# A change to a kernel

A Trainium2 kernel in raw Bass. Each change is traced through the code before it is run; then its result is given, and at the end why.

## The inputs

From the reference program:

~~~python
kernel_name = 'mk_dlrm_tower_d1_rec_r8_524a89'
~~~

The reference program's inputs, by name, type and shape:

~~~text
dense_ctx: float32 [512, 16]
ids: int32 [512, 39]
tbl_0: float32 [1250, 16]
tbl_1: float32 [1250, 16]
tbl_2: float32 [125000, 16]
tbl_3: float32 [1250, 16]
tbl_4: float32 [1250, 16]
tbl_5: float32 [125000, 16]
tbl_6: float32 [125000, 16]
tbl_7: float32 [12500, 16]
tbl_8: float32 [125000, 16]
tbl_9: float32 [1000, 16]
tbl_10: float32 [1000, 16]
tbl_11: float32 [125000, 16]
tbl_12: float32 [1000, 16]
tbl_13: float32 [1250, 16]
tbl_14: float32 [1000, 16]
tbl_15: float32 [12500, 16]
tbl_16: float32 [1250, 16]
tbl_17: float32 [125000, 16]
tbl_18: float32 [1000, 16]
tbl_19: float32 [12500, 16]
tbl_20: float32 [12500, 16]
tbl_21: float32 [12500, 16]
tbl_22: float32 [1000, 16]
tbl_23: float32 [12500, 16]
tbl_24: float32 [12500, 16]
tbl_25: float32 [1000, 16]
tbl_26: float32 [12500, 16]
tbl_27: float32 [1000, 16]
tbl_28: float32 [125000, 16]
tbl_29: float32 [1000, 16]
tbl_30: float32 [1000, 16]
tbl_31: float32 [1250, 16]
tbl_32: float32 [1000, 16]
tbl_33: float32 [1250, 16]
tbl_34: float32 [12500, 16]
tbl_35: float32 [1250, 16]
tbl_36: float32 [1250, 16]
tbl_37: float32 [1000, 16]
tbl_38: float32 [12500, 16]
W_top1: float32 [400, 512]
b_top1: float32 [512]
W_top2: float32 [512, 256]
b_top2: float32 [256]
W_top3: float32 [256, 1]
L0_rec_w0: float32 [1521, 128]
L0_rec_w1: float32 [4992, 128]
L0_rec_w2: float32 [4992, 128]
L0_rec_b0: float32 [128]
L0_rec_b1: float32 [128]
L0_rec_b2: float32 [128]
~~~

## The kernel

This version passes the check below.

~~~python
import concourse.bass as bass
import numpy as np
from concourse import mybir
from contextlib import ExitStack
FIELDS = 39
EMB = 16
BATCH = 512
UNITS = 128
TOP1, TOP2 = 512, 256
CB = 32
CHUNKS = BATCH // CB
ROWS = CB * EMB
COLS = 128
TILES = ROWS // COLS
GATHERS = 10
SLOT_FIELDS = 128 // CB
LAST_SLOTS = FIELDS * CB - (GATHERS - 1) * 128
OFFSETS = (FIELDS + 1) // 2
PER_TILE = 128 // FIELDS
PAIR_TILES = -(-OFFSETS // PER_TILE)
PAIR_ROWS = PER_TILE * FIELDS
LAST_PAIR_ROWS = (OFFSETS - PER_TILE * (PAIR_TILES - 1)) * FIELDS
PAIR_OFFSETS = list(range(1, OFFSETS)) + [0]
PAIR_GROUPS = [[0, 1], [2, 3], [4, 5], [6]]
NP = len(PAIR_GROUPS)
SCRATCH_FIELDS = FIELDS + 5 * SLOT_FIELDS
DMA_SCRATCH = 4096
PER_BANK = 4
A_BANKS = 4
BANKS = -(-FIELDS // PER_BANK)
D_BANKS = BANKS - A_BANKS
A_FIELDS = A_BANKS * PER_BANK
D_FIELDS = FIELDS - A_FIELDS
A_RING, D_RING = 2, 3
SUMS = 4
PATTERN = ["D", "A", "D", "D", "A", "D", "A", "D", "D", "A"]
JOBS = []
for _it in range(CHUNKS + 1):
    JOBS += [(1, _it, _q) for _q in range(TILES)] if _it < CHUNKS else []
    JOBS += [(2, _it - 1, _q) for _q in range(TILES)] if _it else []
NJ = len(JOBS)
JOB_AT = {j: n for n, j in enumerate(JOBS)}
def step_at(it, q):
    return JOB_AT[(1, it, q) if q < TILES else (2, it - 1, q - TILES)]
FINISHES = [(0, 0, None, None), (0, 1, (1, 1), (1, 16)), (1, 0, (step_at(1, 0), 3), (step_at(1, 1), 3))]
for _it in range(1, CHUNKS + 1):
    if _it >= 2:
        _q = 0 if _it < CHUNKS else TILES
        FINISHES.append((2, _it - 2, (step_at(_it, _q), 3), (step_at(_it, _q + 1), 3)))
    if _it < CHUNKS - 1:
        FINISHES.append((0, _it + 1, (step_at(_it, 3), 3), (step_at(_it, 4), 3)))
    if _it < CHUNKS:
        FINISHES.append((1, _it, (step_at(_it, 4), 3), (step_at(_it, 5), 3)))
FINISHES.append((2, CHUNKS - 1, None, None))
FINISH_NO = {(k, c): f for f, (k, c, _, _) in enumerate(FINISHES)}
NORMS = [([(0, 0)], None, None, None), ([(0, 1)], (2, 0), (2, 0), (2, 4)),
         ([(1, 0)], (step_at(1, 1), 7), (step_at(1, 1), 3), (step_at(1, 2), 2))]
for _it in range(1, CHUNKS + 1):
    _items = [(0, _it + 1)] if _it < CHUNKS - 1 else []
    _items += [(1, _it)] if _it < CHUNKS else []
    _items += [(2, _it - 2)] if _it >= 2 else []
    NORMS.append((_items, (step_at(_it, 5), 7), (step_at(_it, 5), 3), (step_at(_it, 6), 2)))
NORMS.append(([(2, CHUNKS - 1)], None, None, None))
NORM_NO = {item: b for b, (items, _, _, _) in enumerate(NORMS) for item in items}
PAIRS_AT, PAIR_MATMULS_AT = {}, {}
for _c in range(1, CHUNKS):
    _it = _c - 1
    if _it == 0:
        _made = [(0, 3), (0, 8), (0, 13), (0, 18)]
        _summed = {(1, 0): [0, 1, 2, 3, 4, 5, 6]}
    else:
        _first = (step_at(_it, 0), 5) if _it == 1 else (step_at(_it - 1, 7), 12)
        _made = [_first, (step_at(_it, 0), 12), (step_at(_it, 1), 12), (step_at(_it, 2), 12)]
        _summed = {(step_at(_it, 1), 1): [0], (step_at(_it, 1), 4): [1], (step_at(_it, 1), 8): [2],
                   (step_at(_it, 2), 1): [3], (step_at(_it, 2), 4): [4], (step_at(_it, 2), 8): [5],
                   (step_at(_it, 3), 1): [6]}
    PAIRS_AT.update({at: (_c, p) for p, at in enumerate(_made)})
    PAIR_MATMULS_AT.update({at: (_c, tiles) for at, tiles in _summed.items()})
TURNS_AT = {((0, 8) if _c == 1 else (step_at(_c - 1, 3), 2)): _c for _c in range(1, CHUNKS)}
TURN_COPIES_AT = {((1, 0) if _c == 1 else (step_at(_c - 1, 3), 1)): _c for _c in range(1, CHUNKS)}
W2_PARTS = [(0, 7), (7, 14), (14, 21), (21, 27), (27, 33), (33, 39)]
W1_PARTS = [(0, 16), (16, 28), (28, 39)]
FEATURE_AT = [0, BATCH, 2 * BATCH + CB]
def cin_kernel(nc, idx_in, base_in, table, ctx_t, w0a, w0b, w1, w2, b0, b1, b2,
               w_top1, b_top1, w_top2, b_top2, w_top3, out):
    f32, f32r, i32 = mybir.dt.float32, mybir.dt.float32r, mybir.dt.int32
    ALU, ACT, AX = mybir.AluOpType, mybir.ActivationFunctionType, mybir.AxisListType
    F32_MAX = float(np.finfo(np.float32).max)
    scratch = nc.dram_tensor("x_scratch", [CHUNKS, SCRATCH_FIELDS * CB, EMB], f32, kind="Internal").ap()
    with ExitStack() as ctx:
        def sb(name, shape, dt=f32):
            return ctx.enter_context(nc.sbuf_tensor(name, shape, dt))
        def pb(name):
            return ctx.enter_context(nc.psum_tensor(name, [128, 512], f32))
        def sem(name):
            return ctx.enter_context(nc.semaphore(name))
        ids_sb = sb("ids_sb", [128, CHUNKS * GATHERS], i32)
        base_sb = sb("base_sb", [128, GATHERS], i32)
        idx = sb("idx", [128, 2, GATHERS], i32)
        gathered = sb("gathered", [128, 2, GATHERS, EMB])
        x_pairs = sb("x_pairs", [128, PAIR_TILES + 1, ROWS])
        x_rot = x_pairs[:, 0:PAIR_TILES, :]
        x_rep = x_pairs[:, PAIR_TILES, :]
        z0 = sb("z0", [128, PAIR_TILES, ROWS])
        w0_sb = sb("w0_sb", [128, PAIR_TILES, UNITS])
        w0b_sb = sb("w0b_sb", [128, PAIR_TILES, UNITS])
        ones = sb("ones", [128, 128])
        identity = sb("identity", [128, 128])
        w_raw = {k: sb(f"w{k}_raw", [128, FIELDS, UNITS]) for k in (1, 2)}
        w_hi = {k: sb(f"w{k}_hi", [128, FIELDS, UNITS], f32r) for k in (1, 2)}
        w_lo = {k: sb(f"w{k}_lo", [128, FIELDS, UNITS], f32r) for k in (1, 2)}
        t = sb("t", [128, 3, ROWS])
        squares = sb("squares", [128, ROWS])
        dsum = sb("dsum", [128, 3, CB])
        ssq = sb("ssq", [128, 3, CB])
        root = sb("root", [128, 3, CB])
        r = sb("r", [128, 3, CB])
        h = sb("h", [128, FEATURE_AT[2] + BATCH])
        prev = sb("prev", [128, 2, ROWS])
        prev_hi = {k: sb(f"prev{k}_hi", [128, 2, ROWS], f32r) for k in (1, 2)}
        prev_lo = {k: sb(f"prev{k}_lo", [128, 2, ROWS], f32r) for k in (1, 2)}
        x_col = sb("x_col", [128, 3, TILES, FIELDS + 1])
        sums = sb("sums", [128, SUMS, PER_BANK, UNITS])
        scaled = sb("scaled", [128, A_BANKS - 1, PER_BANK, UNITS])
        bias = sb("bias", [128, 3])
        top3_sb = sb("top3_sb", [128, TOP2 // 128])
        btop1_sb = sb("btop1_sb", [128, TOP1 // 128])
        btop2_sb = sb("btop2_sb", [128, TOP2 // 128])
        y_sb = sb("y_sb", [1, BATCH])
        top1_sb = w_raw[1][:, 0:12, :].rearrange("p (k a) u -> p k (a u)", k=3)
        top1c_sb = w_raw[1][0:EMB, 12:16, :].rearrange("p a u -> p (a u)")
        ctx_sb = w_raw[1][0:EMB, 16:20, :].rearrange("p a u -> p (a u)")
        top2_sb = w_raw[1][:, 20:28, :].rearrange("p (k a) u -> p k (a u)", k=TOP1 // 128)
        h1 = w_raw[2][:, 0:16, :].rearrange("p (k a) u -> p k (a u)", k=TOP1 // 128)
        h2 = w_raw[2][:, 16:24, :].rearrange("p (k a) u -> p k (a u)", k=TOP2 // 128)
        bank_a = [pb(f"bank_a{n}") for n in range(A_RING)]
        bank_d = [pb(f"bank_d{n}") for n in range(D_RING)]
        acc0 = pb("acc0")
        turned = pb("turned")
        small = pb("small")
        norm2 = small[:, 0:3 * CB]
        x_turned = small[:, 3 * CB:3 * CB + TILES * (FIELDS + 1)]
        ids_loaded = sem("ids_loaded")
        idx_made = sem("idx_made")
        gather_done = sem("gather_done")
        scratch_stored = sem("scratch_stored")
        pairs_loaded = [sem(f"pairs_loaded{p}") for p in range(NP)]
        w0_loaded = sem("w0_loaded")
        w0_folded = sem("w0_folded")
        bias_loaded = sem("bias_loaded")
        w_loaded = {k: sem(f"w{k}_loaded") for k in (1, 2)}
        w_hi_made = {k: sem(f"w{k}_hi_made") for k in (1, 2)}
        w_lo_made = {k: sem(f"w{k}_lo_made") for k in (1, 2)}
        ones_made = sem("ones_made")
        identity_made = sem("identity_made")
        pairs_made = sem("pairs_made")
        pairs_summed = sem("pairs_summed")
        x_turn_done = sem("x_turn_done")
        x_col_made = sem("x_col_made")
        a_ready = sem("a_ready")
        a_scaled = sem("a_scaled")
        a_added = sem("a_added")
        d_ready = sem("d_ready")
        d_added = sem("d_added")
        merged = sem("merged")
        turn_done = sem("turn_done")
        biased = sem("biased")
        squared = sem("squared")
        values_summed = sem("values_summed")
        squares_summed = sem("squares_summed")
        norm_done = sem("norm_done")
        root_done = sem("root_done")
        r_step = sem("r_step")
        h_ready = sem("h_ready")
        prev_made = {k: sem(f"prev{k}_made") for k in (1, 2)}
        prev_hi_made = {k: sem(f"prev{k}_hi_made") for k in (1, 2)}
        prev_lo_made = {k: sem(f"prev{k}_lo_made") for k in (1, 2)}
        top_loaded = sem("top_loaded")
        top_bias_loaded = sem("top_bias_loaded")
        h1_ps = sem("h1_ps")
        h1_done = sem("h1_done")
        h2_ps = sem("h2_ps")
        h2_done = sem("h2_done")
        y_ps = sem("y_ps")
        y_done = sem("y_done")
        y_stored = sem("y_stored")
        PAIR_LOADS = [sum(PER_TILE * g[0] + kk < OFFSETS for kk in range(PER_TILE)) + (PER_TILE if g[0] == 0 else 0)
                      for g in PAIR_GROUPS]
        R_STEPS = 4
        def d_fields_of(d):
            return min(PER_BANK, D_FIELDS - d * PER_BANK)
        def d_count(n, d):
            return n * D_FIELDS + min(PER_BANK * (d + 1), D_FIELDS)
        def x_of(c, q, m):
            return x_col[:, c % 3, q, m:m + 1]
        def bdim(ap):
            return ap.rearrange("p (b e) -> p b e", e=EMB)
        def feature_columns(items):
            k, c = items[0]
            first = h[:, FEATURE_AT[k] + c * CB:FEATURE_AT[k] + (c + 1) * CB]
            ats = [FEATURE_AT[k] + c * CB for k, c in items]
            steps = {b - a for a, b in zip(ats, ats[1:])} or {CB}
            assert len(steps) == 1
            return bass.AP(first.tensor, first.offset, [first.ap[0], [steps.pop(), len(items)], [1, CB]])
        block = ctx.enter_context(nc.Block())
        @block.gpsimd
        def _(pool):
            def make_rows(c):
                nc.gpsimd.tensor_tensor(out=idx[:, c % 2, :], in0=ids_sb[:, c * GATHERS:(c + 1) * GATHERS],
                                        in1=base_sb[:, :], op=ALU.add).then_inc(idx_made, 1)
            def start_chunk(c):
                if c >= 1:
                    pool.wait_ge(gather_done, c * 16 * GATHERS)
                if c >= 2:
                    pool.wait_ge(scratch_stored, (c - 1) * 48)
                pool.wait_ge(idx_made, c + 1)
                if c + 1 < CHUNKS:
                    make_rows(c + 1)
            def gather(c, j):
                n = 128 if j < GATHERS - 1 else LAST_SLOTS
                nc.gpsimd.indirect_dma_start(
                    out=gathered[0:n, c % 2, j, :], out_offset=None, in_=table[:, :],
                    in_offset=bass.IndirectOffsetOnAxis(ap=idx[0:n, c % 2, j:j + 1], axis=0)
                ).then_inc(gather_done, 16)
            def add_bank(n, a):
                pool.wait_ge(a_scaled, A_BANKS * n + a + 1)
                if a > 1:
                    pool.wait_ge(a_added, A_BANKS * n + a - 1)
                nc.gpsimd.tensor_tensor(out=sums[:, n % SUMS, :, :], in0=sums[:, n % SUMS, :, :],
                                        in1=scaled[:, a - 1, :, :], op=ALU.add).then_inc(a_added, 1)
            def halve(n):
                pool.wait_ge(a_added, A_BANKS * n + A_BANKS - 1)
                nc.gpsimd.tensor_tensor(out=sums[:, n % SUMS, 0:2, :], in0=sums[:, n % SUMS, 0:2, :],
                                        in1=sums[:, n % SUMS, 2:4, :], op=ALU.add).then_inc(a_added, 1)
            def low(k, c):
                pool.wait_ge(prev_hi_made[k], c + 1)
                nc.gpsimd.tensor_tensor(out=prev_lo[k][:, c % 2, :], in0=prev[:, k - 1, :],
                                        in1=prev_hi[k][:, c % 2, :].bitcast(f32),
                                        op=ALU.subtract).then_inc(prev_lo_made[k], 1)
            pool.wait_ge(ids_loaded, 32)
            make_rows(0)
            start_chunk(0)
            for j in range(GATHERS):
                gather(0, j)
            nc.gpsimd.memset(ones[:, :], 1.0).then_inc(ones_made, 1)
            pool.wait_ge(ones_made, 1)
            nc.gpsimd.affine_select(out=identity[:, :], in_=ones[:, :], pattern=[[-1, 128]], base=0,
                                    channel_multiplier=1, compare_op=ALU.is_equal,
                                    fill=0.0).then_inc(identity_made, 1)
            start_chunk(1)
            for j in range(GATHERS):
                gather(1, j)
            low(1, 0)
            for a in range(1, A_BANKS):
                add_bank(0, a)
            halve(0)
            for n in range(NJ):
                k, c, q = JOBS[n]
                it, place = (c, q) if k == 1 else (c + 1, q + TILES)
                lows = [(k + 1, c) for items, _, _, at in NORMS if at and at[0] == n for k, c in items if k < 2]
                per_step = 3 if it == 0 else 2
                first = place * per_step if it + 2 < CHUNKS else GATHERS
                if it + 2 < CHUNKS and place == 0:
                    start_chunk(it + 2)
                for a in range(1, A_BANKS):
                    if n + 1 < NJ:
                        add_bank(n + 1, a)
                    if a <= per_step and first + a - 1 < GATHERS:
                        gather(it + 2, first + a - 1)
                    if a == A_BANKS - 1 and lows:
                        low(*lows[0])
                if n + 1 < NJ:
                    halve(n + 1)
                for item in lows[1:]:
                    low(*item)
        @block.sync
        def _(sp):
            def store_chunk(c):
                g = gathered[:, c % 2, :, :]
                dst = scratch[c, :, :]
                full = (GATHERS - 1) * 128
                sp.wait_ge(gather_done, (c + 1) * 16 * GATHERS)
                sp.dma_start(dst[0:full, :].rearrange("(j p) e -> p j e", p=128),
                             g[:, 0:GATHERS - 1, :]).then_inc(scratch_stored, 16)
                sp.dma_start(dst[full:full + LAST_SLOTS, :].rearrange("(j p) e -> p j e", p=LAST_SLOTS),
                             g[0:LAST_SLOTS, GATHERS - 1:GATHERS, :]).then_inc(scratch_stored, 16)
                sp.dma_start(dst[FIELDS * CB:SCRATCH_FIELDS * CB, :].rearrange("(j p) e -> p j e", p=128),
                             g[:, 0:5, :]).then_inc(scratch_stored, 16)
            def load_pairs(c, p):
                rows = scratch[c, :, :].rearrange("(m b) e -> m (b e)", b=CB)
                tiles = PAIR_GROUPS[p]
                for kk in range(PER_TILE):
                    at = slice(kk * FIELDS, (kk + 1) * FIELDS)
                    if p == 0:
                        sp.dma_start(x_rep[at, :], rows[0:FIELDS, :]).then_inc(pairs_loaded[p], 16)
                    offsets = [PAIR_OFFSETS[PER_TILE * i + kk] for i in tiles if PER_TILE * i + kk < OFFSETS]
                    if offsets:
                        first = rows[offsets[0]:offsets[0] + FIELDS, :]
                        window = bass.AP(first.tensor, first.offset,
                                         [[ROWS, FIELDS], [PER_TILE * ROWS, len(offsets)], [1, ROWS]])
                        sp.dma_start(x_rot[at, tiles[0]:tiles[0] + len(offsets), :],
                                     window).then_inc(pairs_loaded[p], 16)
            sp.dma_start(ids_sb[:, :], idx_in).then_inc(ids_loaded, 16)
            sp.dma_start(base_sb[:, :], base_in).then_inc(ids_loaded, 16)
            store_chunk(0)
            for c in range(CHUNKS):
                sp.wait_ge(scratch_stored, (c + 1) * 48)
                if c:
                    sp.wait_ge(pairs_made, c * NP)
                    sp.wait_ge(x_turn_done, c)
                for p in range(NP):
                    load_pairs(c, p)
                if c + 1 < CHUNKS:
                    store_chunk(c + 1)
                if c == 2:
                    sp.wait_ge(w_lo_made[1], len(W1_PARTS))
                    sp.wait_ge(w_lo_made[2], len(W2_PARTS))
                    sp.dma_start(top1c_sb, w_top1[3 * 128:3 * 128 + EMB, :]).then_inc(top_loaded, 16)
                    sp.dma_start(ctx_sb, ctx_t).then_inc(top_loaded, 16)
                    sp.dma_start(top1_sb, w_top1[0:3 * 128, :].rearrange("(k p) n -> p k n", p=128)
                                 ).then_inc(top_loaded, 16)
                    sp.dma_start(top2_sb, w_top2.rearrange("(k p) n -> p k n", p=128)).then_inc(top_loaded, 16)
            sp.wait_ge(y_done, 1)
            sp.dma_start(out, y_sb[:, :]).then_inc(y_stored, 16)
            sp.wait_ge(y_stored, 16)
        @block.scalar
        def _(act):
            def split_high(k, part, lo, hi):
                act.wait_ge(w_loaded[k], 16 * (part + 1))
                nc.scalar.activation(w_hi[k][:, lo:hi, :], w_raw[k][:, lo:hi, :], ACT.Copy).then_inc(w_hi_made[k], 1)
            def scale_bank(n, a):
                k, c, q = JOBS[n]
                at = A_BANKS * n + a
                act.wait_ge(a_ready, at + 1)
                if a == 0:
                    if n >= SUMS:
                        act.wait_ge(turn_done, n - SUMS + 1)
                    to = sums[:, n % SUMS, :, :]
                else:
                    if n >= 1:
                        act.wait_ge(a_added, A_BANKS * (n - 1) + a)
                    to = scaled[:, a - 1, :, :]
                for i in range(PER_BANK):
                    op = nc.scalar.activation(to[:, i, :], bank_a[at % A_RING][:, i * UNITS:(i + 1) * UNITS], ACT.Copy,
                                              scale=x_of(c, q, a * PER_BANK + i))
                op.then_inc(a_scaled, 1)
            def copy_x(c):
                act.wait_ge(x_turn_done, c + 1)
                if c >= 3:
                    act.wait_ge(d_added, d_count(JOB_AT[2, c - 3, TILES - 1], D_BANKS - 1))
                nc.scalar.activation(x_col[:, c % 3, :, :], x_turned.rearrange("p (q m) -> p q m", m=FIELDS + 1),
                                     ACT.Copy).then_inc(x_col_made, 1)
            def finish(k, c):
                f = FINISH_NO[k, c]
                if k == 0:
                    act.wait_ge(pairs_summed, c + 1)
                else:
                    act.wait_ge(turn_done, JOB_AT[k, c, TILES - 1] + 1)
                ps = acc0 if k == 0 else turned
                if c:
                    if k < 2:
                        act.wait_ge(prev_made[k + 1], c)
                    else:
                        act.wait_ge(values_summed, FINISH_NO[k, c - 1] + 1)
                nc.scalar.activation(t[:, k, :], ps[:, :], ACT.Identity, bias=bias[:, k:k + 1]).then_inc(biased, 1)
                if f:
                    act.wait_ge(squares_summed, f)
                nc.scalar.activation(squares[:, :], ps[:, :], ACT.Square, bias=bias[:, k:k + 1]).then_inc(squared, 1)
            def roots(b):
                ks = [k for k, _ in NORMS[b][0]]
                act.wait_ge(norm_done, b + 1)
                if b:
                    act.wait_ge(r_step, b * R_STEPS)
                nc.scalar.activation(root[:, ks[0]:ks[-1] + 1, :],
                                     norm2[:, ks[0] * CB:(ks[-1] + 1) * CB].rearrange("p (k b) -> p k b", b=CB),
                                     ACT.Sqrt).then_inc(root_done, 1)
            def high(k, c):
                act.wait_ge(prev_made[k], c + 1)
                nc.scalar.activation(prev_hi[k][:, c % 2, :], prev[:, k - 1, :],
                                     ACT.Copy).then_inc(prev_hi_made[k], 1)
            act.dma_start(w0_sb[0:PAIR_ROWS, :, :], w0a).then_inc(w0_loaded, 16)
            act.dma_start(w0b_sb[0:PAIR_ROWS, :, :], w0b).then_inc(w0_loaded, 16)
            for k, b in enumerate((b0, b1, b2)):
                act.dma_start(bias[:, k:k + 1], b).then_inc(bias_loaded, 16)
            for part, (lo, hi) in enumerate(W1_PARTS):
                if part:
                    act.wait_ge(w_loaded[1], 16 * part)
                act.dma_start(w_raw[1][:, lo:hi, :], w1[:, lo:hi, :]).then_inc(w_loaded[1], 16)
            for part, (lo, hi) in enumerate(W1_PARTS):
                split_high(1, part, lo, hi)
            act.wait_ge(pairs_loaded[NP - 1], PAIR_LOADS[NP - 1] * 16)
            act.dma_start(top3_sb[:, :], w_top3).then_inc(top_bias_loaded, 16)
            act.dma_start(btop1_sb[:, :], b_top1).then_inc(top_bias_loaded, 16)
            act.dma_start(btop2_sb[:, :], b_top2).then_inc(top_bias_loaded, 16)
            act.dma_start(w_raw[2][:, 0:W2_PARTS[0][1], :], w2[:, 0:W2_PARTS[0][1], :]).then_inc(w_loaded[2], 16)
            act.wait_ge(bias_loaded, 48)
            copy_x(0)
            finish(0, 0)
            roots(0)
            high(1, 0)
            for a in range(A_BANKS):
                scale_bank(0, a)
            for n in range(NJ):
                highs = [(k + 1, c) for items, _, _, at in NORMS if at and at[0] == n for k, c in items if k < 2]
                if n < len(W2_PARTS):
                    lo, hi = W2_PARTS[n]
                    split_high(2, n, lo, hi)
                    if n + 1 < len(W2_PARTS):
                        lo, hi = W2_PARTS[n + 1]
                        act.dma_start(w_raw[2][:, lo:hi, :], w2[:, lo:hi, :]).then_inc(w_loaded[2], 16)
                for a in range(A_BANKS):
                    if n + 1 < NJ:
                        scale_bank(n + 1, a)
                    if (n, a) in TURN_COPIES_AT:
                        copy_x(TURN_COPIES_AT[n, a])
                    for b, (_, _, at, _) in enumerate(NORMS):
                        if at == (n, a):
                            roots(b)
                    for k, c, at, _ in FINISHES:
                        if at == (n, a):
                            finish(k, c)
                    if a >= 2 and a - 2 < len(highs):
                        high(*highs[a - 2])
            finish(2, CHUNKS - 1)
            roots(len(NORMS) - 1)
            act.wait_ge(top_bias_loaded, 3 * 16)
            tops = [acc0, bank_a[0], bank_a[1], bank_d[0]]
            for n in range(TOP1 // 128):
                act.wait_ge(h1_ps, n + 1)
                nc.scalar.activation(h1[:, n, :], tops[n][:, :], ACT.Relu,
                                     bias=btop1_sb[:, n:n + 1]).then_inc(h1_done, 1)
            for n in range(TOP2 // 128):
                act.wait_ge(h2_ps, n + 1)
                nc.scalar.activation(h2[:, n, :], bank_d[1 + n][:, :], ACT.Relu,
                                     bias=btop2_sb[:, n:n + 1]).then_inc(h2_done, 1)
            act.wait_ge(y_ps, 1)
            nc.scalar.copy(y_sb[:, :], turned[0:1, :]).then_inc(y_done, 1)
        @block.tensor
        def _(pe):
            def three_terms(bank, k, c, q, m, count):
                at = slice(q * COLS, (q + 1) * COLS)
                lo, hi = prev_lo[k][:, c % 2, at], prev_hi[k][:, c % 2, at]
                to = bank[:, 0:count * UNITS]
                w_h = w_hi[k][:, m:m + count, :].rearrange("p m u -> p (m u)")
                w_l = w_lo[k][:, m:m + count, :].rearrange("p m u -> p (m u)")
                nc.tensor.matmul(to, lo, w_h, start=True, stop=False)
                nc.tensor.matmul(to, hi, w_l, start=False, stop=False)
                return nc.tensor.matmul(to, hi, w_h, start=False, stop=True)
            def bank_for_act(n, a):
                k, c, q = JOBS[n]
                at = A_BANKS * n + a
                if n == 0:
                    m = a * PER_BANK
                    pe.wait_ge(w_lo_made[1], 1 + sum(m >= lo for lo, _ in W1_PARTS[1:]))
                if (k, c, q) == (2, 0, 0) and a == 0:
                    pe.wait_ge(w_lo_made[2], len(W2_PARTS))
                if q == 0 and a == 0:
                    pe.wait_ge(prev_lo_made[k], c + 1)
                if at >= A_RING:
                    pe.wait_ge(a_scaled, at - A_RING + 1)
                three_terms(bank_a[at % A_RING], k, c, q, a * PER_BANK, PER_BANK).then_inc(a_ready, 1)
            def bank_for_dve(n, d):
                k, c, q = JOBS[n]
                at = D_BANKS * n + d
                if n == 0:
                    pe.wait_ge(w_lo_made[1], len(W1_PARTS))
                if at >= D_RING:
                    pe.wait_ge(d_added, d_count(*divmod(at - D_RING, D_BANKS)))
                three_terms(bank_d[at % D_RING], k, c, q, A_FIELDS + d * PER_BANK,
                            d_fields_of(d)).then_inc(d_ready, 1)
            def turn_sums(n):
                k, c, q = JOBS[n]
                pe.wait_ge(merged, n + 1)
                if q == 0 and n >= TILES:
                    k, c, _ = JOBS[n - 1]
                    pe.wait_ge(squared, FINISH_NO[k, c] + 1)
                nc.tensor.transpose(turned[:, q * COLS:(q + 1) * COLS], sums[:, n % SUMS, 0, :],
                                    identity[:, :]).then_inc(turn_done, 1)
            def turn_x(c):
                pe.wait_ge(pairs_loaded[0], (c + 1) * PAIR_LOADS[0] * 16)
                if c:
                    pe.wait_ge(x_col_made, c)
                if begun["norms"]:
                    pe.wait_ge(r_step, begun["norms"] * R_STEPS)
                begun["turns"] += 1
                for q in range(TILES):
                    op = nc.tensor.transpose(x_turned[:, q * (FIELDS + 1):(q + 1) * (FIELDS + 1)],
                                             x_rep[0:FIELDS + 1, q * COLS:(q + 1) * COLS],
                                             identity[0:FIELDS + 1, 0:FIELDS + 1])
                op.then_inc(x_turn_done, 1)
            def pair_matmul(c, tile):
                group = [p for p in range(NP) if tile in PAIR_GROUPS[p]][0]
                if tile == 0 and c:
                    pe.wait_ge(squared, FINISH_NO[0, c - 1] + 1)
                if tile == PAIR_GROUPS[group][0]:
                    pe.wait_ge(pairs_made, c * NP + group + 1)
                rows = LAST_PAIR_ROWS if tile == PAIR_TILES - 1 else PAIR_ROWS
                mm = nc.tensor.matmul(acc0[:, :], w0_sb[0:rows, tile, :], z0[0:rows, tile, :],
                                      start=(tile == 0), stop=(tile == PAIR_TILES - 1))
                if tile == PAIR_TILES - 1:
                    mm.then_inc(pairs_summed, 1)
            def norms(b):
                items = NORMS[b][0]
                ks = [k for k, _ in items]
                pe.wait_ge(squares_summed, max(FINISH_NO[item] for item in items) + 1)
                if b:
                    pe.wait_ge(r_step, b * R_STEPS)
                pe.wait_ge(x_col_made, begun["turns"])
                begun["norms"] += 1
                nc.tensor.matmul(norm2[:, ks[0] * CB:(ks[-1] + 1) * CB], ones[:, :],
                                 ssq[:, ks[0]:ks[-1] + 1, :].rearrange("p k b -> p (k b)"),
                                 start=True, stop=True).then_inc(norm_done, 1)
            begun = {"turns": 0, "norms": 0}
            pe.wait_ge(identity_made, 1)
            turn_x(0)
            pe.wait_ge(w0_folded, 2)
            for tile in range(PAIR_TILES):
                pair_matmul(0, tile)
            norms(0)
            for a in range(A_BANKS):
                bank_for_act(0, a)
            for n in range(NJ):
                d = a = 0
                for place, whose in enumerate(PATTERN):
                    if whose == "D":
                        bank_for_dve(n, d)
                        d += 1
                    else:
                        if n + 1 < NJ:
                            bank_for_act(n + 1, a)
                        a += 1
                    if place == 5 and n:
                        turn_sums(n - 1)
                    if (n, place) in TURNS_AT:
                        turn_x(TURNS_AT[n, place])
                    if (n, place) in PAIR_MATMULS_AT:
                        c, tiles = PAIR_MATMULS_AT[n, place]
                        for tile in tiles:
                            pair_matmul(c, tile)
                    for b, (_, at, _, _) in enumerate(NORMS):
                        if at == (n, place):
                            norms(b)
            N1, N2 = TOP1 // 128, TOP2 // 128
            tops = [acc0, bank_a[0], bank_a[1], bank_d[0]]
            feats = [(top1c_sb, ctx_sb)] + \
                    [(top1_sb[:, k, :], h[:, FEATURE_AT[k]:FEATURE_AT[k] + BATCH]) for k in range(3)]
            def top1(n, k):
                w, x = feats[k]
                return nc.tensor.matmul(tops[n][:, :], w[:, n * 128:(n + 1) * 128], x, start=(k == 0), stop=(k == 3))
            pe.wait_ge(top_loaded, 4 * 16)
            pe.wait_ge(h_ready, len(NORMS) - 2)
            pe.wait_ge(a_scaled, A_BANKS * NJ)
            pe.wait_ge(squared, FINISH_NO[0, CHUNKS - 1] + 1)
            for n in range(2):
                for k in range(3):
                    top1(n, k)
            turn_sums(NJ - 1)
            for k in range(3):
                top1(2, k)
            norms(len(NORMS) - 1)
            pe.wait_ge(d_added, NJ * D_FIELDS)
            for k in range(3):
                top1(3, k)
            pe.wait_ge(h_ready, len(NORMS))
            for n in range(N1):
                top1(n, 3).then_inc(h1_ps, 1)
            pe.wait_ge(top_bias_loaded, 3 * 16)
            for k in range(N1):
                pe.wait_ge(h1_done, k + 1)
                for n in range(N2):
                    mm = nc.tensor.matmul(bank_d[1 + n][:, :], top2_sb[:, k, n * 128:(n + 1) * 128], h1[:, k, :],
                                          start=(k == 0), stop=(k == N1 - 1))
                    if k == N1 - 1:
                        mm.then_inc(h2_ps, 1)
            for k in range(N2):
                pe.wait_ge(h2_done, k + 1)
                mm = nc.tensor.matmul(turned[0:1, :], top3_sb[:, k:k + 1], h2[:, k, :],
                                      start=(k == 0), stop=(k == N2 - 1))
            mm.then_inc(y_ps, 1)
        @block.vector
        def _(dve):
            def split_low(k, part, lo, hi):
                dve.wait_ge(w_hi_made[k], part + 1)
                nc.vector.tensor_tensor(out=w_lo[k][:, lo:hi, :], in0=w_raw[k][:, lo:hi, :],
                                        in1=w_hi[k][:, lo:hi, :].bitcast(f32),
                                        op=ALU.subtract).then_inc(w_lo_made[k], 1)
            def make_pairs(c, p):
                tiles = PAIR_GROUPS[p]
                count = len(tiles)
                dve.wait_ge(pairs_loaded[p], (c + 1) * (PAIR_LOADS[p] * 16))
                if c and p == 0:
                    dve.wait_ge(pairs_summed, c)
                rows = LAST_PAIR_ROWS if tiles[-1] == PAIR_TILES - 1 else PAIR_ROWS
                nc.vector.tensor_tensor(out=z0[0:rows, tiles[0]:tiles[0] + count, :],
                                        in0=x_rep[0:rows, :].unsqueeze(1).to_broadcast([rows, count, ROWS]),
                                        in1=x_rot[0:rows, tiles[0]:tiles[0] + count, :],
                                        op=ALU.mult).then_inc(pairs_made, 1)
            def add_field(n, u):
                k, c, q = JOBS[n]
                d, i = divmod(u, PER_BANK)
                at = n * D_FIELDS + u
                if i == 0:
                    dve.wait_ge(d_ready, D_BANKS * n + d + 1)
                if u < 2:
                    dve.wait_ge(a_added, A_BANKS * (n + 1))
                else:
                    dve.wait_ge(d_added, at - 1)
                total = sums[:, n % SUMS, u % 2, :]
                nc.vector.scalar_tensor_tensor(
                    out=total, in0=bank_d[(D_BANKS * n + d) % D_RING][:, i * UNITS:(i + 1) * UNITS],
                    scalar=x_of(c, q, A_FIELDS + u), in1=total, op0=ALU.mult, op1=ALU.add).then_inc(d_added, 1)
            def merge(n):
                dve.wait_ge(d_added, (n + 1) * D_FIELDS)
                nc.vector.tensor_tensor(out=sums[:, n % SUMS, 0, :], in0=sums[:, n % SUMS, 0, :],
                                        in1=sums[:, n % SUMS, 1, :], op=ALU.add).then_inc(merged, 1)
            def sum_values(k, c):
                dve.wait_ge(biased, FINISH_NO[k, c] + 1)
                nc.vector.tensor_reduce(dsum[:, k, :], bdim(t[:, k, :]), AX.X, ALU.add).then_inc(values_summed, 1)
            def sum_squares(k, c):
                dve.wait_ge(squared, FINISH_NO[k, c] + 1)
                nc.vector.tensor_reduce(ssq[:, k, :], bdim(squares[:, :]), AX.X, ALU.add).then_inc(squares_summed, 1)
            def span_of(b):
                ks = [k for k, _ in NORMS[b][0]]
                return slice(ks[0], ks[-1] + 1)
            def reciprocal_step(b, step):
                s = span_of(b)
                if step == 0:
                    dve.wait_ge(root_done, b + 1)
                    nc.vector.reciprocal(r[:, s, :], root[:, s, :]).then_inc(r_step, 1)
                    return
                dve.wait_ge(r_step, b * R_STEPS + step)
                if step == 1:
                    sq = norm2[:, s.start * CB:s.stop * CB].rearrange("p (k b) -> p k b", b=CB)
                    nc.vector.scalar_tensor_tensor(out=root[:, s, :], in0=sq, scalar=F32_MAX, in1=r[:, s, :],
                                                   op0=ALU.min, op1=ALU.mult).then_inc(r_step, 1)
                if step == 2:
                    nc.vector.scalar_tensor_tensor(out=root[:, s, :], in0=root[:, s, :], scalar=-0.5, in1=r[:, s, :],
                                                   op0=ALU.mult, op1=ALU.mult).then_inc(r_step, 1)
                if step == 3:
                    nc.vector.scalar_tensor_tensor(out=r[:, s, :], in0=root[:, s, :], scalar=1.5, in1=r[:, s, :],
                                                   op0=ALU.add, op1=ALU.mult).then_inc(r_step, 1)
            def features(b):
                s = span_of(b)
                dve.wait_ge(r_step, (b + 1) * R_STEPS)
                dve.wait_ge(values_summed, max(FINISH_NO[item] for item in NORMS[b][0]) + 1)
                nc.vector.tensor_tensor(out=feature_columns(NORMS[b][0]), in0=r[:, s, :], in1=dsum[:, s, :],
                                        op=ALU.mult).then_inc(h_ready, 1)
            def make_prev(b, k, c):
                dve.wait_ge(r_step, (b + 1) * R_STEPS)
                if c:
                    dve.wait_ge(prev_lo_made[k], c)
                if c >= 2:
                    dve.wait_ge(d_ready, D_BANKS * (JOB_AT[k, c - 2, TILES - 1] + 1))
                nc.vector.tensor_tensor(out=bdim(prev[:, k - 1, :]), in0=bdim(t[:, k - 1, :]),
                                        in1=r[:, k - 1, :].unsqueeze(2).to_broadcast([128, CB, EMB]),
                                        op=ALU.mult).then_inc(prev_made[k], 1)
            dve.wait_ge(w0_loaded, 32)
            full = slice(0, PAIR_TILES - 1)
            nc.vector.tensor_tensor(out=w0_sb[0:PAIR_ROWS, full, :], in0=w0_sb[0:PAIR_ROWS, full, :],
                                    in1=w0b_sb[0:PAIR_ROWS, full, :], op=ALU.add).then_inc(w0_folded, 1)
            last = PAIR_TILES - 1
            nc.vector.tensor_tensor(out=w0_sb[0:FIELDS, last, :], in0=w0_sb[0:FIELDS, last, :],
                                    in1=w0b_sb[0:FIELDS, last, :], op=ALU.add).then_inc(w0_folded, 1)
            for part, (lo, hi) in enumerate(W1_PARTS):
                split_low(1, part, lo, hi)
            for p in range(NP):
                make_pairs(0, p)
            sum_values(0, 0)
            sum_squares(0, 0)
            for step in range(R_STEPS):
                reciprocal_step(0, step)
            make_prev(0, 1, 0)
            features(0)
            for n in range(NJ):
                for u in range(D_FIELDS):
                    add_field(n, u)
                    if u == 1 and n:
                        merge(n - 1)
                    for b, (items, _, _, at) in enumerate(NORMS):
                        if at and at[0] == n:
                            since = u - at[1]
                            if since in (0, 1, 2, 3):
                                reciprocal_step(b, since)
                            prevs = [(k + 1, c) for k, c in items if k < 2]
                            if since in (4, 6) and since // 2 - 2 < len(prevs):
                                make_prev(b, *prevs[since // 2 - 2])
                            if since == 5:
                                features(b)
                    for k, c, _, at in FINISHES:
                        if at == (n, u):
                            sum_values(k, c)
                        if at and at == (n, u - 3):
                            sum_squares(k, c)
                    if (n, u) in PAIRS_AT:
                        make_pairs(*PAIRS_AT[n, u])
                    if u == 20 and n < len(W2_PARTS):
                        split_low(2, n, *W2_PARTS[n])
            merge(NJ - 1)
            sum_values(2, CHUNKS - 1)
            sum_squares(2, CHUNKS - 1)
            for step in range(R_STEPS):
                reciprocal_step(len(NORMS) - 1, step)
            features(len(NORMS) - 1)
def kernel(**inputs):
    import concourse.bacc as bacc
    from concourse.bass_utils import run_bass_kernel_spmd
    def lay(a):
        return np.ascontiguousarray(a)
    tables = [np.asarray(inputs[f"tbl_{f}"]) for f in range(FIELDS)]
    starts = np.concatenate([[0], np.cumsum([a.shape[0] for a in tables])])[:FIELDS].astype(np.int32)
    slot_fields = GATHERS * SLOT_FIELDS
    def slots(a):
        a = a.reshape(CHUNKS, CB, FIELDS).transpose(0, 2, 1)
        a = np.concatenate([a, np.zeros((CHUNKS, slot_fields - FIELDS, CB), a.dtype)], axis=1)
        a = a.reshape(CHUNKS, GATHERS, SLOT_FIELDS * CB)
        return lay(a.transpose(2, 0, 1).reshape(128, CHUNKS * GATHERS))
    order_a = np.zeros((PAIR_ROWS, PAIR_TILES), np.int64)
    order_b = np.zeros((PAIR_ROWS, PAIR_TILES), np.int64)
    for n, k in enumerate(PAIR_OFFSETS):
        for i in range(FIELDS):
            j = (i + k) % FIELDS
            at = (n % PER_TILE * FIELDS + i, n // PER_TILE)
            order_a[at], order_b[at] = i * FIELDS + j, j * FIELDS + i
    w0 = np.asarray(inputs["L0_rec_w0"])
    def units_first(w):
        return lay(w.reshape(FIELDS, UNITS, UNITS).transpose(1, 0, 2))
    arrays = {
        "ids": slots(np.asarray(inputs["ids"])),
        "bases": lay(slots(np.broadcast_to(starts, (BATCH, FIELDS)))[:, 0:GATHERS]),
        "table": lay(np.concatenate(tables, axis=0)),
        "ctx_t": lay(np.asarray(inputs["dense_ctx"]).T),
        "w0a": lay(w0[order_a]),
        "w0b": lay(w0[order_b]),
        "w1": units_first(np.asarray(inputs["L0_rec_w1"])),
        "w2": units_first(np.asarray(inputs["L0_rec_w2"])),
        "b0": lay(np.asarray(inputs["L0_rec_b0"]).reshape(UNITS, 1)),
        "b1": lay(np.asarray(inputs["L0_rec_b1"]).reshape(UNITS, 1)),
        "b2": lay(np.asarray(inputs["L0_rec_b2"]).reshape(UNITS, 1)),
        "w_top1": lay(inputs["W_top1"]),
        "b_top1": lay(np.asarray(inputs["b_top1"]).reshape(TOP1 // 128, 128).T),
        "w_top2": lay(inputs["W_top2"]),
        "b_top2": lay(np.asarray(inputs["b_top2"]).reshape(TOP2 // 128, 128).T),
        "w_top3": lay(np.asarray(inputs["W_top3"]).reshape(TOP2 // 128, 128).T),
    }
    nc = bacc.Bacc("TRN2", target_bir_lowering=False, num_devices=1, dynamic_dma_scratch_size=DMA_SCRATCH)
    args = [nc.dram_tensor(f"in_{name}", a.shape, mybir.dt.from_np(a.dtype), kind="ExternalInput").ap()
            for name, a in arrays.items()]
    args.append(nc.dram_tensor("scores", (1, BATCH), mybir.dt.float32, kind="ExternalOutput").ap())
    cin_kernel(nc, *args)
    got = run_bass_kernel_spmd(nc, [{f"in_{name}": a for name, a in arrays.items()}], core_ids=[0])
    return got.results[0]["scores"].reshape(BATCH, 1)
~~~

## The check

Each version is built for the chip and then run in the instruction-level simulator with its race detector on. The run must end, and the outputs must be finite and agree with the reference within bounds. A version can fail by a data race, a semaphore race, a deadlock, NaN or inf, wrong values, a read of memory that it has not written, or a refusal by the build. The simulator fills memory that was never written with NaN and refuses most reads of bytes that still belong to an earlier tile. The race detector takes semaphore waits and drains, with what follows from them, as order. Queue order serves between TensorE's matmuls and transposes, except in the row-tile case below; on another engine it does not order a compute instruction's write after an earlier compute instruction's read, whatever the distance. It also counts as data races, when nothing orders them, two engines on one PSUM bank and 32-partition quadrant, reads included; two matmuls from different row tiles of one tiling mode into one bank and quadrant; and two Pool instructions in which different Q7 cores both read or both write the same 16 partitions, the cores being counted from each operand's start partition. A wait on an engine's compute instruction covers its earlier compute instructions. Most reads of SBUF or PSUM bytes last written under another tensor's name are refused, padding included.

## Change 1, to the kernel above

~~~diff
--- before.py
+++ after.py
@@ -32,7 +32,8 @@
 A_FIELDS = A_BANKS * PER_BANK
 D_FIELDS = FIELDS - A_FIELDS
 A_RING, D_RING = 2, 3
-SUMS = 4
+SUMS = 5
+LEAD = 6
 PATTERN = ["D", "A", "D", "D", "A", "D", "A", "D", "D", "A"]
 JOBS = []
 for _it in range(CHUNKS + 1):
@@ -42,42 +43,51 @@
 JOB_AT = {j: n for n, j in enumerate(JOBS)}
 def step_at(it, q):
     return JOB_AT[(1, it, q) if q < TILES else (2, it - 1, q - TILES)]
-FINISHES = [(0, 0, None, None), (0, 1, (1, 1), (1, 16)), (1, 0, (step_at(1, 0), 3), (step_at(1, 1), 3))]
+FINISHES = [(0, 0, None, None), (0, 1, (1, 0), (1, 5)), (1, 0, (step_at(1, 0), 3), (step_at(1, 1), 3))]
 for _it in range(1, CHUNKS + 1):
     if _it >= 2:
         _q = 0 if _it < CHUNKS else TILES
         FINISHES.append((2, _it - 2, (step_at(_it, _q), 3), (step_at(_it, _q + 1), 3)))
     if _it < CHUNKS - 1:
-        FINISHES.append((0, _it + 1, (step_at(_it, 3), 3), (step_at(_it, 4), 3)))
+        FINISHES.append((0, _it + 1, (step_at(_it, 3), 0), (step_at(_it, 3), 14)))
     if _it < CHUNKS:
         FINISHES.append((1, _it, (step_at(_it, 4), 3), (step_at(_it, 5), 3)))
 FINISHES.append((2, CHUNKS - 1, None, None))
 FINISH_NO = {(k, c): f for f, (k, c, _, _) in enumerate(FINISHES)}
-NORMS = [([(0, 0)], None, None, None), ([(0, 1)], (2, 0), (2, 0), (2, 4)),
+NORMS = [([(0, 0)], None, None, None), ([(0, 1)], (1, 6), (1, 2), (1, 16)),
          ([(1, 0)], (step_at(1, 1), 7), (step_at(1, 1), 3), (step_at(1, 2), 2))]
 for _it in range(1, CHUNKS + 1):
-    _items = [(0, _it + 1)] if _it < CHUNKS - 1 else []
-    _items += [(1, _it)] if _it < CHUNKS else []
+    if _it < CHUNKS - 1:
+        NORMS.append(([(0, _it + 1)], (step_at(_it, 4), 1), (step_at(_it, 4), 0), (step_at(_it, 4), 6)))
+    _items = [(1, _it)] if _it < CHUNKS else []
     _items += [(2, _it - 2)] if _it >= 2 else []
     NORMS.append((_items, (step_at(_it, 5), 7), (step_at(_it, 5), 3), (step_at(_it, 6), 2)))
 NORMS.append(([(2, CHUNKS - 1)], None, None, None))
+HALVES_AT = {}
+for _b, (_items, _, _, _at) in enumerate(NORMS):
+    for _k, _c in _items:
+        if _at and _k < 2:
+            if _c == (1 if _k == 0 else 0):
+                HALVES_AT[_k + 1, _c] = (2, 0) if _k == 0 else (step_at(1, 2), 1)
+            else:
+                HALVES_AT[_k + 1, _c] = (step_at(_c - 1, 5), 0) if _k == 0 else (step_at(_c, 6), 2)
 NORM_NO = {item: b for b, (items, _, _, _) in enumerate(NORMS) for item in items}
 PAIRS_AT, PAIR_MATMULS_AT = {}, {}
 for _c in range(1, CHUNKS):
     _it = _c - 1
     if _it == 0:
-        _made = [(0, 3), (0, 8), (0, 13), (0, 18)]
-        _summed = {(1, 0): [0, 1, 2, 3, 4, 5, 6]}
+        _made = [(0, 1), (0, 6), (0, 11), (0, 16)]
+        _summed = {(0, 5): [0, 1], (0, 7): [2, 3], (0, 9): [4, 5], (1, 0): [6]}
     else:
-        _first = (step_at(_it, 0), 5) if _it == 1 else (step_at(_it - 1, 7), 12)
-        _made = [_first, (step_at(_it, 0), 12), (step_at(_it, 1), 12), (step_at(_it, 2), 12)]
-        _summed = {(step_at(_it, 1), 1): [0], (step_at(_it, 1), 4): [1], (step_at(_it, 1), 8): [2],
-                   (step_at(_it, 2), 1): [3], (step_at(_it, 2), 4): [4], (step_at(_it, 2), 8): [5],
-                   (step_at(_it, 3), 1): [6]}
+        _first = (step_at(_it, 0), 2) if _it == 1 else (step_at(_it - 1, 7), 12)
+        _made = [_first, (step_at(_it, 0), 12), (step_at(_it, 1), 12), (step_at(_it, 2), 5)]
+        _summed = {(step_at(_it, 0), 5): [0], (step_at(_it, 0), 8): [1], (step_at(_it, 1), 1): [2],
+                   (step_at(_it, 1), 4): [3], (step_at(_it, 2), 1): [4], (step_at(_it, 2), 4): [5],
+                   (step_at(_it, 2), 8): [6]}
     PAIRS_AT.update({at: (_c, p) for p, at in enumerate(_made)})
     PAIR_MATMULS_AT.update({at: (_c, tiles) for at, tiles in _summed.items()})
-TURNS_AT = {((0, 8) if _c == 1 else (step_at(_c - 1, 3), 2)): _c for _c in range(1, CHUNKS)}
-TURN_COPIES_AT = {((1, 0) if _c == 1 else (step_at(_c - 1, 3), 1)): _c for _c in range(1, CHUNKS)}
+TURNS_AT = {((0, 4) if _c == 1 else (step_at(_c - 1, 3), 2)): _c for _c in range(1, CHUNKS)}
+TURN_COPIES_AT = {((0, 2) if _c == 1 else (step_at(_c - 1, 3), 1)): _c for _c in range(1, CHUNKS)}
 W2_PARTS = [(0, 7), (7, 14), (14, 21), (21, 27), (27, 33), (33, 39)]
 W1_PARTS = [(0, 16), (16, 28), (28, 39)]
 FEATURE_AT = [0, BATCH, 2 * BATCH + CB]
@@ -222,12 +232,17 @@
                     out=gathered[0:n, c % 2, j, :], out_offset=None, in_=table[:, :],
                     in_offset=bass.IndirectOffsetOnAxis(ap=idx[0:n, c % 2, j:j + 1], axis=0)
                 ).then_inc(gather_done, 16)
-            def add_bank(n, a):
-                pool.wait_ge(a_scaled, A_BANKS * n + a + 1)
+            def add_bank(at):
+                n, a = divmod(at, A_BANKS)
+                if n >= NJ or a == 0:
+                    return
+                pool.wait_ge(a_scaled, at + 1)
                 if a > 1:
                     pool.wait_ge(a_added, A_BANKS * n + a - 1)
                 nc.gpsimd.tensor_tensor(out=sums[:, n % SUMS, :, :], in0=sums[:, n % SUMS, :, :],
                                         in1=scaled[:, a - 1, :, :], op=ALU.add).then_inc(a_added, 1)
+                if a == A_BANKS - 1:
+                    halve(n)
             def halve(n):
                 pool.wait_ge(a_added, A_BANKS * n + A_BANKS - 1)
                 nc.gpsimd.tensor_tensor(out=sums[:, n % SUMS, 0:2, :], in0=sums[:, n % SUMS, 0:2, :],
@@ -251,28 +266,22 @@
             for j in range(GATHERS):
                 gather(1, j)
             low(1, 0)
-            for a in range(1, A_BANKS):
-                add_bank(0, a)
-            halve(0)
+            for at in range(LEAD):
+                add_bank(at)
             for n in range(NJ):
                 k, c, q = JOBS[n]
                 it, place = (c, q) if k == 1 else (c + 1, q + TILES)
-                lows = [(k + 1, c) for items, _, _, at in NORMS if at and at[0] == n for k, c in items if k < 2]
                 per_step = 3 if it == 0 else 2
                 first = place * per_step if it + 2 < CHUNKS else GATHERS
                 if it + 2 < CHUNKS and place == 0:
                     start_chunk(it + 2)
-                for a in range(1, A_BANKS):
-                    if n + 1 < NJ:
-                        add_bank(n + 1, a)
-                    if a <= per_step and first + a - 1 < GATHERS:
+                for a in range(A_BANKS):
+                    add_bank(A_BANKS * n + LEAD + a)
+                    if 1 <= a <= per_step and first + a - 1 < GATHERS:
                         gather(it + 2, first + a - 1)
-                    if a == A_BANKS - 1 and lows:
-                        low(*lows[0])
-                if n + 1 < NJ:
-                    halve(n + 1)
-                for item in lows[1:]:
-                    low(*item)
+                    for item, at in HALVES_AT.items():
+                        if at == (n, a):
+                            low(*item)
         @block.sync
         def _(sp):
             def store_chunk(c):
@@ -328,9 +337,11 @@
             def split_high(k, part, lo, hi):
                 act.wait_ge(w_loaded[k], 16 * (part + 1))
                 nc.scalar.activation(w_hi[k][:, lo:hi, :], w_raw[k][:, lo:hi, :], ACT.Copy).then_inc(w_hi_made[k], 1)
-            def scale_bank(n, a):
+            def scale_bank(at):
+                n, a = divmod(at, A_BANKS)
+                if n >= NJ:
+                    return
                 k, c, q = JOBS[n]
-                at = A_BANKS * n + a
                 act.wait_ge(a_ready, at + 1)
                 if a == 0:
                     if n >= SUMS:
@@ -398,10 +409,9 @@
             finish(0, 0)
             roots(0)
             high(1, 0)
-            for a in range(A_BANKS):
-                scale_bank(0, a)
+            for at in range(LEAD):
+                scale_bank(at)
             for n in range(NJ):
-                highs = [(k + 1, c) for items, _, _, at in NORMS if at and at[0] == n for k, c in items if k < 2]
                 if n < len(W2_PARTS):
                     lo, hi = W2_PARTS[n]
                     split_high(2, n, lo, hi)
@@ -409,8 +419,7 @@
                         lo, hi = W2_PARTS[n + 1]
                         act.dma_start(w_raw[2][:, lo:hi, :], w2[:, lo:hi, :]).then_inc(w_loaded[2], 16)
                 for a in range(A_BANKS):
-                    if n + 1 < NJ:
-                        scale_bank(n + 1, a)
+                    scale_bank(A_BANKS * n + LEAD + a)
                     if (n, a) in TURN_COPIES_AT:
                         copy_x(TURN_COPIES_AT[n, a])
                     for b, (_, _, at, _) in enumerate(NORMS):
@@ -419,8 +428,9 @@
                     for k, c, at, _ in FINISHES:
                         if at == (n, a):
                             finish(k, c)
-                    if a >= 2 and a - 2 < len(highs):
-                        high(*highs[a - 2])
+                    for item, at in HALVES_AT.items():
+                        if at == (n, a):
+                            high(*item)
             finish(2, CHUNKS - 1)
             roots(len(NORMS) - 1)
             act.wait_ge(top_bias_loaded, 3 * 16)
@@ -446,9 +456,11 @@
                 nc.tensor.matmul(to, lo, w_h, start=True, stop=False)
                 nc.tensor.matmul(to, hi, w_l, start=False, stop=False)
                 return nc.tensor.matmul(to, hi, w_h, start=False, stop=True)
-            def bank_for_act(n, a):
+            def bank_for_act(at):
+                n, a = divmod(at, A_BANKS)
+                if n >= NJ:
+                    return
                 k, c, q = JOBS[n]
-                at = A_BANKS * n + a
                 if n == 0:
                     m = a * PER_BANK
                     pe.wait_ge(w_lo_made[1], 1 + sum(m >= lo for lo, _ in W1_PARTS[1:]))
@@ -517,8 +529,8 @@
             for tile in range(PAIR_TILES):
                 pair_matmul(0, tile)
             norms(0)
-            for a in range(A_BANKS):
-                bank_for_act(0, a)
+            for at in range(LEAD):
+                bank_for_act(at)
             for n in range(NJ):
                 d = a = 0
                 for place, whose in enumerate(PATTERN):
@@ -526,8 +538,7 @@
                         bank_for_dve(n, d)
                         d += 1
                     else:
-                        if n + 1 < NJ:
-                            bank_for_act(n + 1, a)
+                        bank_for_act(A_BANKS * n + LEAD + a)
                         a += 1
                     if place == 5 and n:
                         turn_sums(n - 1)
~~~

### Trace

**1. Hunks.**
- `SUMS` 4→5 (`sums` gains a slot); new `LEAD = 6`.
- `FINISHES`: the layer-0 finishes move earlier (`biased`, `squared`, `t`, `acc0`).
- `NORMS`: layer 0 gets its own entries; new `HALVES_AT` places `high` and `low`. `PAIRS_AT`, `PAIR_MATMULS_AT`, `TURNS_AT`, `TURN_COPIES_AT` move.
- Pool: `add_bank(at)` takes a flat index and calls `halve`.
- Pool loop: `add_bank(4n+6+a)`; `low` comes from `HALVES_AT`.
- ACT: `scale_bank(at)`, with a prologue of 6 banks; `highs` removed.
- ACT loop: `scale_bank(4n+6+a)`, and `high` from `HALVES_AT` last in each slot.
- PE: `bank_for_act(at)`, a prologue of 6, loop index `4n+6+a`.

**2. Numbering.** Jobs 0–3 are (1,0,q). For it = 1..15, `step_at(it,q)` = 8·it−4+q. Iteration 16 has only layer-2 jobs, 124–127 = (2,15,q), so NJ = 128. In `PATTERN` the A banks sit at places 1, 4, 6, 9. In job n, a=0,1 make banks 2,3 of job n+1, and a=2,3 make banks 0,1 of job n+2. Bank 0 of job m, which carries `pe.wait_ge(prev_lo_made[k], c + 1)` when q = 0, is therefore issued at PE (m−2, place 6) and scaled at ACT (m−2, a=2).

**3. Space.** Bytes per partition: index tensors and `gathered` 2040, `x_pairs` 16384, `z0` 14336, the two w0 tensors 7168, `ones` and `identity` 1024, six weight tensors 119808, `t` 6144, `squares` 2048, four small tensors 1536, `h` 6272, `prev` 4096, hi/lo 16384, `x_col` 1920, `sums` 10240, `scaled` 6144, biases 44, `y_sb` 2048. The total is 217636. The Trainium skill page "SBUF — State Buffer" gives 224 KiB active per partition, 229376 bytes; the kernel asks for a scratch of 4096, leaving 225280. It fits by about 7.6 KB.

**4. `sums` and `scaled`.** Is slot m%5 overwritten before its transpose? `act.wait_ge(turn_done, n - SUMS + 1)` waits for `turn_sums(m−5)`, issued at PE (m−4, 5), two jobs before ACT needs it. `scaled[a−1]` is guarded by `act.wait_ge(a_added, A_BANKS * (n - 1) + a)`. `a_added` still rises four times per job: three adds and `halve`. Both are closed by waits.

**5. First trips.**
- `turn_x(1)` at PE (0,4) needs the chunk-1 loads, which need `pairs_made` 4 and `x_turn_done` 1, both from the prologue.
- The pair matmuls at (0,5), (0,7), (0,9), (1,0) need DVE (0,1), (0,6), (0,11), (0,16). Those need D banks from places 0, 2, 3, 7, all earlier on PE.
- `finish(0,1)` at ACT (1,0) needs `pairs_summed` 2 from PE (1,0). `sum_squares` runs at DVE (1,8), `norms(1)` at PE (1,6), `roots` at ACT (1,2), `make_prev` at DVE (1,20).
- `high(1,1)` and `low(1,1)` run at (2,0). Job 4, bank 0 (at=16) needs them at PE (2,6), and ACT scales it at (2,2), after the `high`.
- Is `x_col` of chunk 1 ordered before that scale? `norms(1)` does `pe.wait_ge(x_col_made, begun["turns"])` with value 2, before `a_ready` 17.
- Job 8 = (2,0,0) is issued at PE (6,6). It needs `w_lo_made[2]` 6 from DVE (5,20) and `prev_lo_made[2]` 1. `HALVES_AT[2,0]` = (6,1) and `make_prev` is at DVE (6,6). ACT slot a=1 precedes `scale_bank(32)` at a=2, so there is no cycle.

**6. Gathers.** `1 <= a <= per_step` keeps the old indices. Chunk 2 ends at Pool (3,1), before `make_pairs(2,0)` at DVE (4,2) needs it.

**7. Middle trip, it=2 (jobs 12–19).**
- `finish` order (2,0) at (12,3), (0,3) at (15,0), (1,2) at (16,3) matches numbers 5, 6, 7, and the DVE sums at (13,3), (15,14), (17,3) follow the same order.
- Bank `small`: `turn_x(3)` at (15,2) waits `r_step` for all begun norms, the last finishing at DVE (10,5). The norm at (16,1) waits `x_col_made`. No two engines meet on the bank.
- `high(1,3)` at (17,0) overwrites `prev_hi[1]` slot 1. `make_prev` waits `d_ready` through job (1,1,3) first. Its reader, job 20, is issued at PE (18,6).
- `high(2,2)` at (18,2) serves job (2,2,0) = 24, issued at PE (22,6), four jobs later.
- `feature_columns` for [(1,it),(2,it−2)] has one step, 1056−64−512 = 480, so the assert holds.
- DVE rewrites of `r` and `dsum` follow `dve.wait_ge(d_added, at - 1)` on a later DVE instruction, which covers the earlier reads.

**8. Last trip.** Does the four-job margin of step 7 survive when iteration 16 has no layer-1 jobs?
- `HALVES_AT[2,15]` = `(step_at(15, 6), 2)` = (122, 2).
- The consumer (2,15,0) is job 124. Its bank 0 is at = 496 = 4·122+6+2, issued at PE (122, place 6).
- PE: `bank_for_act(496)` has q=0, a=0, so `pe.wait_ge(prev_lo_made[2], 16)` stands before the matmuls that raise `a_ready` to 497.
- Pool: the 16th increment is `low(2,15)` at (122,2), behind `pool.wait_ge(prev_hi_made[2], 16)`.
- ACT: the 16th increment is `high(2,15)` at (122,2). In that slot `scale_bank(A_BANKS * n + LEAD + a)` = `scale_bank(496)` comes first, with `act.wait_ge(a_ready, 497)`.
- Counts: `high(2,c)` runs once for each c = 0..15, so only 15 increments exist before that slot.

The Trainium skill page "PSUM — Partial Sum Buffer" states that the ScalarE queue is strict FIFO, so `high` cannot pass the blocked wait. ACT waits for PE, PE waits for Pool, and Pool waits for ACT. The cycle holds on every schedule. In the earlier version this bank was issued in job 123, after the `high` of job 122.

**9. Remaining places.** For n ≥ 126 the indices from 512 up return early on all three engines, and `a_scaled` would reach 512 as the tail expects. `h_ready` counts use `len(NORMS)` and follow the longer list. The removed `highs` and `lows` blocks carried no waits of their own; those sit inside `high` and `low`. No operand or instruction is new.

**10. Forecast.** The space fits, and steps 4–7 found each moved access ordered by a wait, so no race is expected before job 122. The cycle of step 8 is certain. The run should stop at job 122 with ACT on `a_ready` 497, PE on `prev_lo_made[2]` 16 and Pool on `prev_hi_made[2]` 16: a deadlock.

Verdict before the run: it deadlocks (chance of passing: 2 in 100).

### Result

The version deadlocked.

~~~text
DeadlockException: Deadlock detected!
simulate(): machine quiescent with 7 timeline(s) still parked — deadlock:
  Core 0: PE waits for PL, PL waits for ACT, ACT waits for PE.
  Core 0: PE is stuck at I-11526 (EventSemaphore, just before kernel.py:456): prev2_lo_made (Sem143) is 15 and must be >= 16. PL I-1900 (TensorTensor, kernel.py:252) would add 1, but PL is stuck at it.
  Core 0: PL is stuck at I-1900 (TensorTensor, kernel.py:252): prev2_hi_made (Sem141) is 15 and must be >= 16. ACT I-5732 (Activation, kernel.py:390) would add 1, but comes 5 instructions after I-5726, where ACT is stuck.
  Core 0: ACT is stuck at I-5726 (EventSemaphore, just before kernel.py:355): a_ready (Sem123) is 496 and must be >= 497. PE I-11529 (Matmult, kernel.py:458) would add 1, but comes 3 instructions after I-11526, where PE is stuck; 15 more instructions would add to it.
  Core 0: SP is stuck at I-2286 (DMACopy, kernel.py:333): y_done (Sem151) is 0 and must be >= 1. ACT I-5853 (TensorCopy, kernel.py:447) would add 1, but comes 98 instructions after I-5726, where ACT is stuck.
  Core 0: DVE is stuck at I-19227 (EventSemaphore, just before kernel.py:620): d_ready (Sem126) is 736 and must be >= 737. PE I-11533 (Matmult, kernel.py:458) would add 1, but comes 6 instructions after I-11526, where PE is stuck; 31 more instructions would add to it.
~~~

## Trying a fix

Step 8 found this cycle: PE lacks prev2_lo_made 16, Pool prev2_hi_made 16, ACT a_ready 497, all in job 122. The `(step_at(_c, 6), 2)` placement must precede bank 496's scale, so slot 1 is needed; the line serves every later layer-2 chunk.

~~~diff
--- before.py
+++ after.py
@@ -71,5 +71,5 @@
                 HALVES_AT[_k + 1, _c] = (2, 0) if _k == 0 else (step_at(1, 2), 1)
             else:
-                HALVES_AT[_k + 1, _c] = (step_at(_c - 1, 5), 0) if _k == 0 else (step_at(_c, 6), 2)
+                HALVES_AT[_k + 1, _c] = (step_at(_c - 1, 5), 0) if _k == 0 else (step_at(_c, 6), 1)
 NORM_NO = {item: b for b, (items, _, _, _) in enumerate(NORMS) for item in items}
 PAIRS_AT, PAIR_MATMULS_AT = {}, {}
~~~

At (122,1) ACT first scales bank 495, which PE issues at place 4, then runs `high(2,15)`; `make_prev` at DVE (122,6) needs only the D bank from place 2. Pool's `low` follows, so PE place 6 can proceed. Chunk (2,0) already uses slot 1. Counts and space stay the same. The remaining risk is a race, or a fault in jobs 122 to 127 or the tail that the deadlock hid; passing is likely. Chance of passing: 91 in 100.

The patched version passed the check.

The run confirms that the cycle is gone, and the check found no fault in the tail; on a chip it was not run. The patch cures the fault. It also moves chunks 1 to 14, which had no cycle, one slot earlier. "slot 1 is needed": slot 0 precedes bank 496's scale too. "needs only the D bank from place 2": DVE (122,6) also rests on place 0's bank and on `roots` at ACT (121,3).

## Why change 1 failed

An increment placed behind a wait on the same queue cannot help meet that wait; the rule comes from the code, and the run bears it out.

Layer-2 chunks 1 to 14 escape because four layer-1 jobs stand ahead of the consumer in `JOBS`, so its bank 0 is issued four jobs after the job of the `high`. Chunk 0 has no such margin, but its `high` stands in slot (6, 1), ahead of `scale_bank(32)`.

The waits are unsatisfiable on any schedule, so a chip would hang too (not run).

The trace in hindsight. Step 8 decided it: its order inside ACT slot (122,2) and its three counts hold. The message also fits step 2's placing: `d_ready` stands at 736 = 6·122+4, the D banks of places 0, 2, 3 and 5 before place 6. The build accepted step 3's space. The patched version passed with steps 4–7's lines otherwise unchanged, which bears out in the simulator that the accesses they name do not race, and it ran step 9's tail, which the first run had not reached. Step 9's "No operand or instruction is new" is false: the layer-0 entries of `NORMS` add fourteen norms, each with its own matmul, square root, reciprocal steps and feature product, and `sums` has a fifth slot. The trace named no second fault, and none showed.

To carry over. When a change lengthens a pipeline's lead over a job list, compute for the chunks with the least margin, such as the first and the last, the slot where the consumer's wait is issued. Check that on every queue of the chain the producer stands before any wait that needs the consumer, including the order inside one slot.
